# A change to a kernel

A Trainium2 kernel in raw Bass. Each change is traced through the code before it is run; then its result is given, and at the end why.

## The inputs

The reference program's inputs, by name, type and shape:

~~~text
x: float32 [1250, 512]
src: int32 [41250]
dst: int32 [41250]
edge_attr_8: float32 [41250, 8]
L0_gnn_ln_g: float32 [512]
L0_gnn_ln_b: float32 [512]
L0_gnn_Wq: float32 [512, 512]
L0_gnn_bq: float32 [512]
L0_gnn_Wk: float32 [512, 512]
L0_gnn_bk: float32 [512]
L0_gnn_Wv: float32 [512, 512]
L0_gnn_bv: float32 [512]
L0_gnn_W1: float32 [512, 512]
L0_gnn_b1: float32 [512]
L0_gnn_W2: float32 [512, 512]
L0_gnn_b2: float32 [512]
L0_mix_Wq: float32 [512, 512]
L0_mix_bq: float32 [512]
L0_mix_Wk: float32 [512, 512]
L0_mix_bk: float32 [512]
L0_mix_Wv: float32 [512, 512]
L0_mix_bv: float32 [512]
L0_mix_Wp: float32 [512, 512]
L0_mix_bp: float32 [512]
~~~

## The kernel

This version passes the check below. Parts that the changes do not touch are left out, as marked.

~~~python
import concourse.bass as bass
from concourse import mybir
from contextlib import ExitStack
F32 = mybir.dt.float32
BF16 = mybir.dt.bfloat16
I32 = mybir.dt.int32
U32 = mybir.dt.uint32
ALU = mybir.AluOpType
ACT = mybir.ActivationFunctionType
AX = mybir.AxisListType
N, D, H = 1250, 512, 8
HD = D // H
E = 41250
P = 128
NT = 10
NP = NT * P
LAST = N - (NT - 1) * P
KC = D // P
# ... lines 19 to 23 left out
QL = 125
CJ = 15
NCH = 22
# ... lines 27 to 34 left out
EMPTY = 1.2345678
# ... lines 36 to 45 left out
GT = E // QL
# ... lines 47 to 76 left out
        self.eng, self.sem, self.n = eng, sem, 0
# ... lines 78 to 80 left out
    def link(self, instruction):
        self.inc(instruction)
        self.eng.wait_ge(self.sem, self.n)
# ... lines 84 to 121 left out
def gps_layer(nc, x, src, dst, w_edge, ln_g, ln_b, Wq, bq, Wk, bk, Wv, bv, W1, b1, W2, b2,
              mWq, mbq, mWk, mbk, mWv, mbv, mWp, mbp, out):
    ctx = ExitStack()
    with ctx:
        ctx.enter_context(nc.allow_non_contiguous_dma(reason="columns of biases; rows of edges"))
        def sb(name, shape, dt=F32):
            return ctx.enter_context(nc.sbuf_tensor(name, shape, dt))
        def sem(name):
            return ctx.enter_context(nc.semaphore(name))
# ... lines 131 to 138 left out
        QT = sb("QT", [P, KC, NP])
        V = sb("V", [P, NT, D])
        QMN = sb("QMN", [P, KC * NP])
# ... lines 142 to 189 left out
        slot = [ar(2048 * i, 2048).rearrange("p (k n) -> p k n", k=KC) for i in range(4)]
        xnT = ar(8192, 5120).rearrange("p (k n) -> p k n", k=KC)
        x2T = [ar(13312 + 2048 * i, 2048).rearrange("p (k n) -> p k n", k=KC) for i in range(2)]
        ta = ar(17408, 2048).rearrange("p (t d) -> p t d", t=4)
        stg = [ar(19520 + 512 * i, 512) for i in range(2)]
        crow = ar(19520, P, 6 * KC)
        folds = [ar(19520 + 512 * i, 512) for i in range(2)]
        ball = ar(20488, 512)
        KM = [ar(13312 + 512 * i, 512) for i in range(2)]
        VM = [ar((14336, 19456)[i], 520).rearrange("p (h c) -> p h c", h=H) for i in range(2)]
        zK = ar(19976, 512)
        eK = ar(20488, 512)
        eQ = [ar(17408 + 1024 * i, 512) for i in range(2)]
        rQ = [ar(17920 + 1024 * i, 512) for i in range(2)]
        KVW = ar(8192, 2048).rearrange("p (k n) -> p k n", k=KC)
        W1T = ar(10240, 2048).rearrange("p (k n) -> p k n", k=KC)
        sWq, sWk, sWv, sMq = slot
        sMk, sMv, sMp, sW1 = slot[0], slot[1], slot[2], slot[3]
        sW2 = ar(14856, 2048).rearrange("p (k n) -> p k n", k=KC)
        W12 = slot[1]
        kvBD = ar(12288, 512).rearrange("p (k n) -> p k n", k=KC)
        kvT = ar(12800, 512).rearrange("p (k n) -> p k n", k=KC)
        ksE = ar(17408, KC * 32).rearrange("p (k h) -> p k h", k=KC)
        dT = ar(17952, NP)
        zN = ar(21032, NT * H).rearrange("p (t h) -> p t h", t=NT)
        zb = [ar(19520 + 512 * i, 512) for i in range(2)]
        iota_i = ar(20544, 330).bitcast(I32)
        steps1250 = ar(20874, 330)
        lists = ar(21204, 10 * SLOTS, QL).rearrange("p (i s) -> p i s", s=SLOTS)
        QM = QMN[:, :].rearrange("p (k n) -> p k n", k=KC)
        num = QMN[:, :].rearrange("p (t d) -> p t d", t=NT)
        key = QMN[0:QL, 0:NCH * WIN].rearrange("p (k w) -> p k w", w=WIN)
        r2B = QMN[:, 1760:3040]
        same = QMN[0:QL, 3040:3520].bitcast(BF16).rearrange("p (j h) -> p j h", j=CJ)
        loser = QMN[0:QL, 3520:3850].rearrange("p (k j) -> p k j", k=NCH)
        e1 = QMN[0:QL, 4000:4330]
        e2 = QMN[0:QL, 4330:4660]
        zeq = QMN[0:QL, 4330:4660].rearrange("p (k j) -> p k j", k=NCH)
        cell = QMN[0:QL, 4660:4990].rearrange("p (k j) -> p k j", k=NCH)
        oneslot = QMN[0:QL, 0:SLOTS * X].rearrange("p (s x) -> p s x", s=SLOTS)
        oc1 = QMN[0:QL, 4000:4160].rearrange("p (c s) -> p c s", c=NT)
        cum = QMN[0:QL, 4160:4320].rearrange("p (c s) -> p c s", c=NT)
        slm = QMN[0:QL, 4320:4480].rearrange("p (c s) -> p c s", c=NT)
        dmx = QMN[0:QL, 4480:4640].rearrange("p (c s) -> p c s", c=NT)
        tot = QMN[0:QL, 3040:3050]
        adj = QMN[0:QL, 3056:3066]
        sW = V[0:QL, 0:4, :].rearrange("p t d -> p (t d)")[:, 0:NCH * WIN].bitcast(I32).rearrange("p (k w) -> p k w", w=WIN)
# ... lines 237 to 243 stand in the diff
        PT = [[[half[2 * i + hh] for hh in range(2)] for i in range(4)] for half in (wide, wide, narrow)]
        Wt = [ar(15392, 4096).rearrange("p (d h) -> p d h", h=H), ar(4096, 4096).rearrange("p (d h) -> p d h", h=H)]
        sets = [[ar(a + 512 * hh, 512) for hh in range(2)] for a in (8192, 9216)] + [[bias_row[1 + hh][:, :] for hh in range(2)]] + [[ar(12288 + 512 * hh, 512) for hh in range(2)]]
        tight = [[ar(8192 + 672 * i + 336 * hh, 336) for hh in range(2)] for i in range(3)]
        ws = [sets, sets, [tight[0], tight[1], sets[2], tight[2]]]
        KVx = [ar(10240 + 1024 * i, 1024) for i in range(3)]
        KTx = [ar(13312 + 440 * i, 440).rearrange("p (k n) -> p k n", k=KC) for i in range(2)]
        pen = [ar(14192 + 256 * i, 256).bitcast(BF16) for i in range(2)]
        tb = ar(14704, 512)
        fo = payf[:, 0:512]
        te = ar(20544, 512)
        te_last, tb_last = ar(15392, 512), ar(15904, 512)
        tm = ar(20032, 512)
        y51 = ar(20544, 408).rearrange("p (t c) -> p t c", t=8)
        hot = ar(20960, 384).rearrange("p (t c) -> p t c", t=8)
        dig = ar(21344, 96).rearrange("p (t c) -> p t c", t=8)
        di = ar(21440, 96).bitcast(I32).rearrange("p (t c) -> p t c", t=8)
        g_src = ar(8192, GT, QL).bitcast(I32)
        g_dst = ar(8522, GT, QL).bitcast(I32)
        g_w = ar(8852, GT * H, QL)
        g_q = ar(11492, 512)
        g_kv = ar(12004, 1024, QL)
        g_st = ar(13028, SW)
        g_r = ar(13556, D + H, QL)
        g_b = ar(14076, H * QL, QL).rearrange("p (h e) -> p h e", h=H)
        g_pen = ar(15076, QL, QL)
        g_eq = ar(15201, QL, QL)
        g_of, g_last = ar(15326, 1, QL), ar(15327, 1, QL)
        g_sc, g_ws, g_tm, g_mn = (ar(15328 + 8 * i, H, QL) for i in range(4))
        g_df, g_ex = (ar(15360 + 16 * i, 16, QL) for i in range(2))
        g_prod = ar(19520, 512)
        g_new = ar(20032, SW, QL)
        g_o, g_d, g_wi = (ar(20560 + i, 1, QL).bitcast(U32) for i in range(3))
        g_rec = ar(20563, H)
        g_init = ar(20571, SW)
        bank = [ctx.enter_context(nc.psum_tensor(f"bank{i}", [P, 512], F32)) for i in range(8)]
        s_const = sem("consts_ready")
        s_zt = sem("empty_tile_ready")
        s_pad = sem("pads_ready")
        s_edges = sem("edges_loaded")
        s_x = [sem(f"x_loaded{j}") for j in range(3)]
        s_xb = sem("x_loaded_first_half")
        s_xpad = sem("x_padded")
        s_col = sem("columns_loaded")
        s_colp = sem("columns_turned")
        s_cols = sem("columns_ready")
        s_row = sem("rows_loaded")
        s_w4 = [sem(f"weights_loaded{i}") for i in range(4)]
        s_mk_l, s_mv_l, s_mp_l, s_w1_l, s_w2_l, s_b2_l, s_mbp_l = (sem(n) for n in (
            "mk_loaded", "mv_loaded", "mp_loaded", "w1_loaded", "w2_loaded", "b2_loaded", "mbp_loaded"))
        s_empty = [sem(f"emptied{i}") for i in range(4)]
        s_pay = [sem(f"weights_of_edges{i}") for i in range(4)]
        s_idx = sem("cells_ready")
        s_sc = [sem(f"scattered{i}") for i in range(2)]
        s_lists = sem("losers_listed")
        s_wx = sem("loser_weights")
        s_xs = sem("losers_scattered")
        s_tot = sem("loser_totals")
        s_base = sem("loser_bases")
        s_hot = sem("loser_slots_ready")
        s_xdp = sem("loser_destinations")
        s_xd = sem("loser_index_ready")
        s_viol = sem("violations_ready")
# ... lines 307 to 312 stand in the diff
        s_sq1 = sem("root1_ready")
        s_v2 = sem("var2_ready")
        s_sq2 = sem("root2_ready")
        s_r2 = sem("gain2_ready")
        s_r2p = sem("gain2_spread")
        s_r2b = sem("gain2_row_ready")
        s_xn = sem("normed")
        s_res = sem("residual_ready")
        s_tt = sem("transposed")
        s_ta = sem("transposes_taken")
        s_td = sem("inputs2_ready")
        s_pr = sem("projected")
        s_pf = [sem(f"projection_taken{i}") for i in range(4)]
        s_bp = sem("biases_folded")
        s_fq = sem("query_parts_copied")
        s_fk = sem("key_parts_copied")
        s_be = sem("biases_ready")
        s_krow = sem("k_rows_staged")
        s_kvst = [sem(f"kv_rows_stored{i}") for i in range(2)]
        s_vst = sem("v_rows_stored")
        s_mqn = sem("mix_q_min")
        s_mqe = sem("mix_q_parts")
        s_qm = sem("mix_q_ready")
        s_mkn = sem("mix_k_min")
        s_mke = sem("mix_k_exp")
        s_km = sem("mix_k_ready")
        s_kv = sem("mix_kv_summed")
        s_kve = sem("mix_kv_ready")
        s_z = sem("mix_z_ready")
        s_zb = sem("mix_z_copied")
        s_wl = [sem(f"tile_loaded{i}") for i in range(2)]
        s_laid = sem("mask_laid")
        s_pen = sem("mask_ready")
        s_s = [sem(f"scores_ready{i}") for i in range(4)]
        s_bk = [sem(f"bank_read{i}") for i in range(NB)]
        s_nm = sem("shift_ready")
        s_exp = sem("exp_ready")
        s_t = sem("probs_transposed")
        s_pv = sem("values_summed")
        s_vfa = sem("first_values_kept")
        s_vfd = sem("values_merged")
        s_df = sem("shift_change_ready")
        s_fo = sem("shift_factor_ready")
        s_r = sem("inverse_ready")
        s_fp = sem("factor_spread")
        s_rb = sem("inverse_copied")
        s_rp = sem("inverse_spread")
# ... lines 360 to 387 left out
        def view(ap, offset, dims):
            return bass.AP(tensor=ap.tensor, offset=offset, ap=[list(d) for d in dims])
        def scattered(eng, k):
            for i in range(2):
                n = (k + 1 - i) // 2
                if n > 0:
                    eng.wait_ge(s_sc[i], 16 * CJ * n)
        def taken(eng, what):
            r = PROJ_OF[what]
            eng.wait_ge(s_pf[r % 4], r // 4 + 1)
        def use(what):
            return bank[USE_OF[what] % NB][:, :]
        def read(what):
            return s_bk[USE_OF[what] % NB]
        def free(eng, what):
            r = USE_OF[what]
            if r >= NB:
                eng.wait_ge(s_bk[r % NB], r // NB)
        def gone(eng, what):
            r = USE_OF[what]
            eng.wait_ge(s_bk[r % NB], r // NB + 1)
        @block.sync
        def _(sp):
            tabz = w_tab.rearrange("(p r c) h -> p r (c h)", p=P, r=NT)
            wq = w_edge.rearrange("(k q j) h -> k q j h", k=NCH, q=QL)
            def load_edges():
                for a, to in ((src, sW), (dst, dW)):
                    sp.dma_start(to[:, 1:NCH, :], view(a, CE - HALO, ((CJ, QL), (CE, NCH - 1), (1, WIN)))).then_inc(s_edges, 16)
                    sp.dma_start(to[5:QL, 0, :], view(a, 5 * CJ - HALO, ((CJ, QL - 5), (1, WIN)))).then_inc(s_edges, 16)
                sp.wait_ge(s_pad, 2)
                for a, to in ((src, sW), (dst, dW)):
                    for q in range(5):
                        sp.dma_start(to[q:q + 1, 0, HALO - CJ * q:WIN], view(a, 0, ((1, 1), (1, CJ * (q + 1))))).then_inc(s_edges, 16)
            def empty(k):
                if k == 0:
                    sp.wait_ge(s_zt, 1)
                if k >= 4:
                    sp.wait_ge(s_empty[k % 4], emptied(k - 4))
                a = EDGE[k - 1] if k else 0
                n = (EDGE[k] - a) * H
                parts = PARTS[k]
                for i in range(parts):
                    b, m = a * H + n // parts * i, n // parts
                    sp.dma_start(tabz[:, :, b:b + m], ztile[:, 0:m].unsqueeze(1).to_broadcast([P, NT, m])).then_inc(s_empty[k % 4], 16)
            def load_weights_of_edges(k):
                if k > 4:
                    scattered(sp, max(k - RING + 1, (k - 3) * 5 // 8))
# ... lines 435 to 445 stand in the diff
                sp.wait_ge(s_pay[k % 4], 16 * (k // 4))
                load_weights_of_edges(k)
                empty(k)
            tabw = w_tab.rearrange("(t p c) h -> t p (c h)", p=P, c=COLS)
            def load_tile(w):
                g, c = w // NT, w % NT
                d0, n = GROUPS[g]
                if c == 0:
                    scattered(sp, READY[g])
                    if g == 2:
                        sp.wait_ge(s_xs, 16 * SLOTS)
                if w == 0:
                    sp.wait_ge(s_pr, PROJ_OF["kvw", KC - 1] + 1)
                if w >= 2:
                    sp.wait_ge(s_nm, 4 * (w - 1))
                sp.dma_start(Wt[w % 2][:, 0:n, :].rearrange("p d h -> p (d h)"), tabw[c, :, d0 * H:(d0 + n) * H]).then_inc(s_wl[w % 2], 16)
            def store(b):
                sp.wait_ge(s_fin, b + 1)
                c0, n = FIN[b]
                if b:
                    sp.dma_start(out[(NT - 1) * P:N, :], XRES[0:LAST, NT - 1, :]).then_inc(s_out, 16)
                    n -= 1
                sp.dma_start(out[c0 * P:(c0 + n) * P, :].rearrange("(t p) d -> p t d", p=P), XRES[:, c0:c0 + n, :]).then_inc(s_out, 16)
            sp.wait_ge(s_flag, 1)
            with sp.If(sp.value_load(flag[0:1, 0:1], min_val=0, max_val=P) > 0):
                scattered(sp, NCH - 1)
                sp.wait_ge(s_xs, 16 * SLOTS)
            for w in range(NW):
                load_tile(w)
            for b in range(2):
                store(b)
            sp.wait_ge(s_out, 48)
        @block.gpsimd
        def _(pool):
            pool.memset(ztile[:, :], EMPTY).then_inc(s_zt, 1)
            pool.memset(ident[:, :], 0.0).then_inc(s_const, 1)
            pool.memset(tri[:, :], 1.0).then_inc(s_const, 1)
            pool.memset(ones[:, :], 1.0).then_inc(s_const, 1)
            pool.memset(eps_c[:, :], EPS).then_inc(s_const, 1)
            pool.iota(iota_i[:, :], [[1250, 330]], base=1, channel_multiplier=0).then_inc(s_const, 1)
            pool.wait_ge(s_const, 5)
            pool.affine_select(out=ident[:, :], in_=ident[:, :], compare_op=ALU.not_equal, fill=1.0,
                               base=0, pattern=[[-1, P]], channel_multiplier=1).then_inc(s_const, 1)
            pool.affine_select(out=tri[:, :], in_=tri[:, :], compare_op=ALU.is_gt, fill=0.0,
                               base=0, pattern=[[1, QL]], channel_multiplier=-1).then_inc(s_const, 1)
            pool.tensor_copy(steps1250[:, :], iota_i[:, :]).then_inc(s_const, 1)
            pool.wait_ge(s_const, 8)
# ... lines 493 to 499 left out
            for k in range(NCH):
# ... lines 501 to 504 left out
                pool.wait_ge(s_idx, k + 1)
# ... lines 506 to 510 left out
            for j in range(SLOTS):
                pool.indirect_dma_start(out=wx[:, j, :], out_offset=None, in_=w_edge,
                                        in_offset=bass.IndirectOffsetOnAxis(ap=e_idx[:, j:j + 1], axis=0),
                                        bounds_check=E - 1, oob_is_err=False).then_inc(s_wx, 16)
# ... lines 515 to 519 left out
            def general():
# ... lines 521 to 524 left out
                pool.dma_start(g_w, w_edge.rearrange("(p t) h -> p (t h)", p=QL)).then_inc(s_gl, 16)
# ... lines 526 to 574 left out
                pool.indirect_dma_start(out=KVx[c % 3][0:X, :], out_offset=None, in_=kv_rows,
                                        in_offset=bass.IndirectOffsetOnAxis(ap=xd[:, c:c + 1], axis=0),
                                        bounds_check=N - 1, oob_is_err=False).then_inc(s_kvx[c % 3], 16)
            pool.wait_ge(s_lg, 1)
            for c in range(FIN[0][1]):
                pool.tensor_scalar(XRES[:, c, :], XRES[:, c, :], lr[:, 2, c:c + 1], lr[:, 3, c:c + 1], ALU.mult, ALU.add).then_inc(s_o, 1)
        @block.scalar
        def _(act):
            ch = Count(act, s_a)
            act.wait_ge(s_xpad, 1)
            def load_x(j):
                t0, n = PIECES[j]
                full = n if j < 2 else n - 1
                act.dma_start(XRES[:, t0:t0 + full, :], x[t0 * P:(t0 + full) * P, :].rearrange("(t p) d -> p t d", p=P)).then_inc(s_x[j], 16)
                if j == 2:
                    act.dma_start(XRES[0:LAST, NT - 1, :], x[(NT - 1) * P:N, :]).then_inc(s_x[j], 16)
            act.dma_start(XRES[:, 0:2, :], x[0:2 * P, :].rearrange("(t p) d -> p t d", p=P)).then_inc(s_xb, 16)
            act.dma_start(XRES[:, 2:4, :], x[2 * P:4 * P, :].rearrange("(t p) d -> p t d", p=P)).then_inc(s_x[0], 16)
            act.dma_start(sWq, wv(Wq)).then_inc(s_w4[0], 16)
            for i, a in enumerate((ln_g, ln_b, bq, bk, mbq, b1)):
                act.dma_start(crow[KC * i:KC * i + KC, :], a.rearrange("(k p) -> k p", p=P)).then_inc(s_col, 16)
            load_x(1)
            def roots(j):
                t0, n = PIECES[j]
                act.wait_ge(s_mvr, t0 + n)
                act.activation(sq[:, 0, t0:t0 + n], MV[:, t0:t0 + n, 1], ACT.Sqrt, bias=eps_c[:, :]).then_inc(s_sq1, 1)
                act.wait_ge(s_v2, j + 1)
                act.activation(sq[:, 1, t0:t0 + n], v2[:, t0:t0 + n], ACT.Sqrt, bias=eps_c[:, :]).then_inc(s_sq2, 1)
            def residual(j):
                t0, n = PIECES[j]
                for t in range(t0, t0 + n):
                    act.wait_ge(s_xn, t + 1)
                    act.activation(XRES[:, t, :], XRES[:, t, :], ACT.Identity, bias=shift[:, t:t + 1], scale=gain[:, t:t + 1]).then_inc(s_res, 1)
            def gain_row(j):
                t0, n = PIECES[j]
                act.wait_ge(s_r2p, j + 1)
                act.activation(r2B[:, t0 * P:(t0 + n) * P], bank[6][:, 0:n * P], ACT.Copy).then_inc(s_r2b, 1)
            def take_x(j):
                t0, n = PIECES[j]
                for k in range(KC):
                    tau = TAU_OF["x", j, k]
                    act.wait_ge(s_tt, tau + 1)
                    act.activation(xnT[:, k, t0 * P:(t0 + n) * P], bank[tau % 2][:, 0:n * P], ACT.Copy).then_inc(s_ta, 1)
            def take_q(j):
                t0, n = PIECES[j]
                for m in range(KC):
                    r = PROJ_OF["q", j, m]
# ... lines 622 to 627 stand in the diff
                        k_rows(K_BEHIND["q", j, m])
            def k_rows(t):
                tau = TAU_OF["k", t]
                r = rows_of(t)
                act.wait_ge(s_tt, tau + 1)
                if t >= 2:
                    act.wait_ge(s_kvst[t % 2], 16 * (t // 2))
                act.activation(stg[t % 2][0:r, :], bank[tau % 2][0:r, :], ACT.Copy).then_inc(s_ta, 1)
                act.wait_ge(s_ta, tau + 1)
                act.dma_start(kv_rows[t * P:t * P + r, 0:D], stg[t % 2][0:r, :]).then_inc(s_kvst[t % 2], 16)
                taken(act, ("v", t))
                act.dma_start(kv_rows[t * P:t * P + r, D:2 * D], V[0:r, t, :]).then_inc(s_vst, 16)
            roots(0)
            act.wait_ge(s_bp, 2)
            act.activation(folds[1], bank[5][:, :], ACT.Copy).then_inc(s_fk, 1)
            gain_row(0)
            take_x(0)
            act.dma_start(sWv, wv(Wv)).then_inc(s_w4[2], 16)
            roots(1)
            for i, a in enumerate((bv, mbk, mbv)):
                act.dma_start(bias_row[i][:, :], a.partition_broadcast(P)).then_inc(s_row, 16)
            load_x(2)
            act.dma_start(sMq, wv(mWq)).then_inc(s_w4[3], 16)
            residual(0)
            for j in range(3):
                take_q(j)
                if j < 2:
                    gain_row(j + 1)
                    take_x(j + 1)
                if j == 0:
                    roots(2)
                if j < 2:
                    residual(j + 1)
                for t in ((), (2, 3, 4, 5), (7, 8))[j]:
                    k_rows(t)
            act.wait_ge(s_pr, PROJ_OF["mq", 0, 0])
            act.dma_start(sMk, wv(mWk)).then_inc(s_mk_l, 16)
            act.dma_start(sMv, wv(mWv)).then_inc(s_mv_l, 16)
            act.dma_start(sMp, wv(mWp)).then_inc(s_mp_l, 16)
            act.mul(mqneg[:, :], cols[:, 4, :], -1.0).then_inc(s_a, 1)
            act.wait_ge(s_a, 1)
            def mix_q(j):
                t0, n = PIECES[j]
                for m in range(KC):
                    r = PROJ_OF["mq", j, m]
                    i = j * KC + m
                    act.wait_ge(s_pr, r + 1)
# ... lines 675 to 779 left out
            def normed():
                act.wait_ge(s_lg, 2)
                for c in range(FIN[1][0], NT):
                    act.activation(XRES[:, c, :], XRES[:, c, :], ACT.Identity, bias=lr[:, 3, c:c + 1], scale=lr[:, 2, c:c + 1]).then_inc(s_ol, 1)
# ... lines 784 to 829 left out
            normed()
        @block.tensor
        def _(pe):
# ... lines 833 to 1023 left out
            def general():
                for c in range(NT):
                    if c:
                        pe.wait_ge(s_g0, c + 1)
                    for k in range(KC):
                        last = nc.tensor.transpose(bank[0][:, k * P:(k + 1) * P], QT[:, k, c * P:(c + 1) * P], ident[:, :])
# ... lines 1030 to 1058 left out
            def scores(d):
# ... lines 1060 to 1065 left out
                for p in (2 * q, 2 * q + 1):
# ... lines 1067 to 1069 left out
                    qs = [QT[64 * hh:64 * hh + 64, p, c * P:(c + 1) * P] for hh in range(2)]
# ... lines 1071 to 1099 left out
            def values(u):
# ... lines 1101 to 1110 left out
                for i, (a, rws, t) in enumerate(bl):
                    for hh in range(2):
                        h = 2 * p + hh
                        v = V[0:rws, t, h * HD:(h + 1) * HD] if t is not None else KVx[c % 3][0:rws, D + h * HD:D + (h + 1) * HD]
# ... lines 1115 to 1145 left out
                w, q = d // 2, d % 2
                if d < ND:
                    scores(d)
                if q == 0 and 2 * NT <= w - 2 < NW - 1:
                    inverse(w - 2)
                if q == 1 and NT <= w - 1 < NW:
                    factor(w - 1)
                if d == ND + 1:
                    values(NU - 2)
                    values(NU - 1)
                    inverse(NW - 1)
                if q == 1 and 2 * NT <= w - 2 < NW:
                    ffn(w - 2)
                if q == 1 and 2 * NT <= w + 1 < NW:
                    loser_k(w + 1)
                if 1 <= d <= ND:
                    transposes(d - 1)
                if 2 <= d <= ND:
                    values(2 * d - 4)
                    values(2 * d - 3)
        @block.vector
        def _(dve):
            ch = Count(dve, s_d)
            v = nc.vector
            ch.link(v.memset(sW[0:5, 0, :], -1))
            v.memset(dW[0:5, 0, :], -1).then_inc(s_pad, 1)
            v.memset(pay[96:P, :, :, :], 0.0).then_inc(s_pad, 1)
            v.memset(XRES[96:P, NT - 1, :], 0.0).then_inc(s_xpad, 1)
            v.memset(idx[96:P, :, :], int(FAR))
            v.memset(viol[:, :], 0.0)
            v.memset(wx[:, :, :], 0.0)
            def edges():
                dve.wait_ge(s_edges, 16 * 14)
                v.tensor_copy(oc[:, :, :], sW[:, :, HALO:WIN])
                ch.link(v.tensor_copy(dc[:, :, :], dW[:, :, HALO:WIN]))
                v.scalar_tensor_tensor(out=key, in0=sW, scalar=float(N), in1=dW, op0=ALU.mult, op1=ALU.add)
                v.tensor_copy(dwin, dW)
                ch.link(v.scalar_tensor_tensor(out=cell, in0=oc[:, :, :], scalar=float(COLS), in1=dc[:, :, :], op0=ALU.mult, op1=ALU.add))
            def detect(k):
                span = view(key, key.offset + k * WIN + 1, (key.ap[0], (1, CJ), (1, HALO - 1)))
                ch.link(v.tensor_tensor(same, span, key[:, k, HALO:WIN].unsqueeze(2).to_broadcast([QL, CJ, HALO - 1]), ALU.is_equal))
                ch.link(v.tensor_reduce(loser[:, k, :], same, AX.X, ALU.max))
                ch.link(v.scalar_tensor_tensor(out=loser[:, k, :], in0=dc[:, k, :], scalar=float(AHEAD[k]), in1=loser[:, k, :], op0=ALU.is_ge, op1=ALU.max))
                v.scalar_tensor_tensor(out=idx[0:QL, k, :], in0=loser[:, k, :], scalar=FAR, in1=cell[:, k, :], op0=ALU.mult, op1=ALU.add).then_inc(s_idx, 1)
            def order_checks():
                ch.link(v.tensor_tensor(dtmp, dwin[:, :, HALO:WIN], dwin[:, :, HALO - 1:WIN - 1], ALU.is_lt))
                ch.link(v.tensor_reduce(viol[:, 1:2], dtmp, AX.XY, ALU.max))
# ... lines 1193 to 1200 stand in the diff
                ch.link(v.tensor_reduce(viol[:, 3:4], dtmp, AX.XY, ALU.max))
                for i in range(2):
                    ch.link(v.tensor_reduce(viol[:, 4 + i:5 + i], dc[:, READY[i]:NCH, :], AX.XY, ALU.min))
                    ch.link(v.tensor_scalar(viol[:, 4 + i:5 + i], viol[:, 4 + i:5 + i], float(GROUPS[i + 1][0]), None, ALU.is_lt))
            def moments(j):
                t0, n = PIECES[j]
                dve.wait_ge(s_xb if j == 0 else s_x[j], 32 if j == 2 else 16)
                for t in range(t0, t0 + n):
                    if t == 2:
                        dve.wait_ge(s_x[0], 16)
                    ch.link(v.bn_stats(stat[:, :], XRES[:, t, :]))
                    ch.inc(v.bn_aggr(MV[:, t, :], stat[:, :]))
                    dve.wait_ge(s_d, ch.n)
                v.memset(df[:, 0, 0:1], 0.0).then_inc(s_mvr, n)
                dve.wait_ge(s_sq1, j + 1)
                a, b = t0, t0 + n
                ch.link(v.reciprocal(r1[:, a:b], sq[:, 0, a:b]))
                ch.link(v.tensor_tensor(v2[:, a:b], r1[:, a:b], r1[:, a:b], ALU.mult))
                v.tensor_tensor(v2[:, a:b], v2[:, a:b], MV[:, a:b, 1], ALU.mult).then_inc(s_v2, 1)
                v.scalar_tensor_tensor(out=shift[:, a:b], in0=MV[:, a:b, 0], scalar=-1.0, in1=r1[:, a:b], op0=ALU.mult, op1=ALU.mult)
                ch.link(v.tensor_scalar(gain[:, a:b], r1[:, a:b], 1.0, None, ALU.add))
            def normed(j):
                t0, n = PIECES[j]
                if j:
                    dve.wait_ge(s_tt, TAU_OF["x", j - 1, KC - 1] + 1)
                for i in range(n):
                    t = t0 + i
                    v.tensor_scalar(ta[:, i, :], XRES[:, t, :], MV[:, t, 0:1], r1[:, t:t + 1], ALU.subtract, ALU.mult).then_inc(s_xn, 1)
                dve.wait_ge(s_sq2, j + 1)
                v.reciprocal(r2[:, t0:t0 + n], sq[:, 1, t0:t0 + n]).then_inc(s_r2, 1)
            def take_x(j):
                t0, n = PIECES[j]
                if j == 2:
                    dve.wait_ge(s_pr, PROJ_OF["v", 3] + 1)
                dve.wait_ge(s_r2b, j + 1)
                for k in range(KC):
                    tau = TAU_OF["x", j, k]
                    dve.wait_ge(s_ta, tau + 1)
                    v.scalar_tensor_tensor(out=x2T[j % 2][:, k, 0:n * P], in0=xnT[:, k, t0 * P:(t0 + n) * P], scalar=cols[:, 0, k:k + 1],
                                           in1=r2B[:, t0 * P:(t0 + n) * P], op0=ALU.mult, op1=ALU.mult).then_inc(s_td, 1)
            def fold_parts():
                dve.wait_ge(s_bp, 1)
                v.tensor_copy(folds[0], bank[7][:, :]).then_inc(s_fq, 1)
            def fold_sums():
                dve.wait_ge(s_bp, 3)
                ch.link(v.tensor_tensor(qbias[:, :], bank[7][:, 0:KC], cols[:, 2, :], ALU.add))
                v.tensor_scalar(qbias[:, :], qbias[:, :], SCALE, None, ALU.mult).then_inc(s_be, 1)
                v.tensor_tensor(kbias[:, :], bank[7][:, KC:2 * KC], cols[:, 3, :], ALU.add).then_inc(s_be, 1)
                dve.wait_ge(s_be, 2)
            def fold_row():
                dve.wait_ge(s_bp, 4)
                dve.wait_ge(s_row, 48)
                ch.link(v.tensor_tensor(bias_row[0][:, :], bank[7][:, :], bias_row[0][:, :], ALU.add))
            def take_k(j, m):
                t0, n = PIECES[j]
                a, b = t0 * P, min((t0 + n) * P, N)
                r = PROJ_OF["k", j, m]
                dve.wait_ge(s_pr, r + 1)
                v.tensor_scalar(KT[:, m, a:b], bank[2 + r % 4][:, 0:b - a], kbias[:, m:m + 1], None, ALU.add).then_inc(s_pf[r % 4], 1)
            def take_v(t):
                r = PROJ_OF["v", t]
                dve.wait_ge(s_pr, r + 1)
                v.tensor_tensor(V[:, t, :], bank[2 + r % 4][:, :], bias_row[0][:, :], ALU.add).then_inc(s_pf[r % 4], 1)
            dve.wait_ge(s_const, 14)
            v.tensor_copy(identb[:, :], ident[:, :])
            ch.link(v.tensor_reduce(fourth[:, :], ident[:, :].rearrange("p (k h) -> p h k", k=KC)[:, 0:H, :], AX.X, ALU.add))
            moments(0)
            normed(0)
            dve.wait_ge(s_colp, 1)
            v.tensor_copy(cols[:, :, :].rearrange("p i k -> p (i k)"), bank[7][:, 32:32 + 6 * KC]).then_inc(s_cols, 1)
            dve.wait_ge(s_cols, 1)
            fold_parts()
            take_x(0)
            fold_sums()
            moments(1)
# ... lines 1276 to 1307 stand in the diff
                ch.link(v.tensor_scalar(out_, out_, RNE, None, ALU.add))
                ch.link(v.tensor_scalar(out_, out_, RNE, None, ALU.subtract))
            flat = lambda a: a.rearrange("p k j -> p (k j)")
            for i, c in enumerate((dc, oc)):
                ch.link(v.tensor_tensor(e1, flat(c[:, :, :]), steps1250[0:QL, :], ALU.add))
                ch.link(v.tensor_tensor(e1, e1, flat(loser), ALU.mult))
                ch.link(v.max(top[:, i, 0:8], e1))
                ch.link(v.match_replace(e2, top[:, i, 0:8], e1, 0.0))
                ch.link(v.max(top[:, i, 8:16], e2))
            ch.link(v.tensor_reduce(viol[:, 7:8], flat(loser), AX.X, ALU.add))
            ch.link(v.tensor_scalar(viol[:, 7:8], viol[:, 7:8], float(SLOTS), None, ALU.is_gt))
            ok, rest, pf, dl, ol, tc_, chn, ei, sl, bad = (lists[:, i, :] for i in range(10))
            ch.link(v.tensor_scalar(ok, top[:, 0, :], 0.5, None, ALU.is_gt))
            ch.link(v.tensor_scalar(bad, ok, -1.0, -FAR, ALU.add, ALU.mult))
            ch.link(v.tensor_scalar(rest, top[:, 0, :], -1.0, None, ALU.add))
            whole(pf, rest, (N - 1) / 2, N)
            ch.link(v.scalar_tensor_tensor(out=dl, in0=pf, scalar=-float(N), in1=rest, op0=ALU.mult, op1=ALU.add))
            ch.link(v.tensor_scalar(rest, top[:, 1, :], -1.0, None, ALU.add))
            ch.link(v.scalar_tensor_tensor(out=ol, in0=pf, scalar=-float(N), in1=rest, op0=ALU.mult, op1=ALU.add))
            whole(chn, pf, (CJ - 1) / 2, CJ)
            whole(tc_, ol, (P - 1) / 2, P)
            ch.link(v.scalar_tensor_tensor(out=ei, in0=chn, scalar=float(CE - CJ), in1=pf, op0=ALU.mult, op1=ALU.add))
            ch.link(v.tensor_scalar(ei, ei, lane[0:QL, 0:1], None, ALU.add))
            v.tensor_tensor(e_idx[:, :], ei, bad, ALU.add).then_inc(s_lists, 1)
            ch.link(v.tensor_tensor(oc1, tc_.unsqueeze(1).to_broadcast([QL, NT, SLOTS]), iota[0:QL, 0:NT].unsqueeze(2).to_broadcast([QL, NT, SLOTS]), ALU.is_equal))
            ch.link(v.tensor_tensor(oc1, oc1, ok.unsqueeze(1).to_broadcast([QL, NT, SLOTS]), ALU.mult))
            ch.link(v.tensor_tensor_scan(flat(cum), flat(oc1), ones[:, 0:1].to_broadcast([QL, NT * SLOTS]), 0.0, ALU.add, ALU.mult))
            v.tensor_reduce(tot, oc1, AX.X, ALU.add).then_inc(s_tot, 1)
            dve.wait_ge(s_tot, 1)
            ch.link(v.tensor_tensor(adj, tot, cum[:, :, SLOTS - 1], ALU.subtract))
            ch.link(v.tensor_tensor(dmx, oc1, dl.unsqueeze(1).to_broadcast([QL, NT, SLOTS]), ALU.mult))
            dve.wait_ge(s_base, 1)
            ch.link(v.tensor_tensor(adj, bank[7][0:QL, 0:NT], adj, ALU.add))
            ch.link(v.tensor_reduce(viol[:, 8:9], bank[7][0:QL, 16:16 + NT], AX.X, ALU.max))
            ch.link(v.tensor_scalar(viol[:, 8:9], viol[:, 8:9], float(X), None, ALU.is_gt))
            ch.link(v.tensor_tensor(slm, cum, adj.unsqueeze(2).to_broadcast([QL, NT, SLOTS]), ALU.add))
            ch.link(v.tensor_tensor(slm, slm, oc1, ALU.mult))
            ch.link(v.tensor_reduce(sl, slm.rearrange("p c s -> p s c"), AX.X, ALU.add))
            ch.link(v.tensor_scalar(sl, sl, -1.0, None, ALU.add))
            ch.link(v.scalar_tensor_tensor(out=rest, in0=ol, scalar=float(COLS), in1=sl, op0=ALU.mult, op1=ALU.add))
            ch.link(v.tensor_scalar(rest, rest, float(N), None, ALU.add))
            v.tensor_tensor(w_idx[:, :], rest, bad, ALU.add).then_inc(s_lists, 1)
            v.tensor_tensor(oneslot, sl.unsqueeze(2).to_broadcast([QL, SLOTS, X]), iota[0:QL, 0:X].unsqueeze(1).to_broadcast([QL, SLOTS, X]), ALU.is_equal).then_inc(s_hot, 1)
            v.tensor_reduce(viol[:, 0:1], viol[:, 1:9], AX.X, ALU.max).then_inc(s_viol, 1)
            dve.wait_ge(s_xdp, 1)
            v.tensor_copy(xd[:, :], bank[7][0:X, 32:32 + NT]).then_inc(s_xd, 1)
            dve.wait_ge(s_flagp, 1)
# ... lines 1355 to 1428 left out
            def general():
# ... lines 1430 to 1442 left out
                with dve.Fori(0, GT) as i:
# ... lines 1444 to 1449 left out
                    gc.link(v.tensor_scalar(g_eq, bank[0][0:QL, 0:QL], g_of, None, ALU.is_equal))
# ... lines 1451 to 1493 left out
            def mask(w):
                n = GROUPS[w // NT][1]
                dve.wait_ge(s_wl[w % 2], 16 * (w // 2 + 1))
                v.tensor_scalar(pen[w % 2][:, 0:n], Wt[w % 2][:, 0:n, 0], EMPTY, -BIG, ALU.is_equal, ALU.mult).then_inc(s_pen, 1)
# ... lines 1498 to 1590 left out
            def digits(b):
# ... lines 1592 to 1610 left out
                ch.link(v.tensor_tensor(hb, iota[:, 0:16].unsqueeze(1).unsqueeze(1).to_broadcast([P, n, 2, 16]),
                                        dg[:, :, 9:11].unsqueeze(3).to_broadcast([P, n, 2, 16]), ALU.is_equal))
# ... lines 1613 to 1711 left out
~~~

## The check

Each version is built for the chip and then run in the instruction-level simulator with its race detector on. The run must end, and the outputs must be finite and agree with the reference within bounds. A version can fail by a data race, a semaphore race, a deadlock, NaN or inf, wrong values, a read of memory that it has not written, or a refusal by the build. The simulator fills memory that was never written with NaN and refuses most reads of bytes that still belong to an earlier tile.

## Change 1, to the kernel above

~~~diff
--- before.py
+++ after.py
@@ -237,7 +237,7 @@
         dW = V[0:QL, 4:8, :].rearrange("p t d -> p (t d)")[:, 0:NCH * WIN].bitcast(I32).rearrange("p (k w) -> p k w", w=WIN)
         dwin = KT[0:QL, 0:2, :].rearrange("p k n -> p (k n)")[:, 0:NCH * WIN].rearrange("p (k w) -> p k w", w=WIN)
         dtmp = QMN[0:QL, 4000:4330].rearrange("p (k j) -> p k j", k=NCH)
-        wchk = V[0:QL, 0:6, :].rearrange("p t d -> p (t d)")[:, 0:330 * H].rearrange("p (t h) -> p t h", h=H)
+        wchk = QT[0:QL, :, 4 * P:4 * P + 704]
         wide = [ar(a, 512) for a in (0, 512, 1024, 1536, 20544, 21056, 19520, 20032)]
         payf = pay[:, :, :, :].rearrange("p r j h -> p (r j h)")
         narrow = [ar(384 * i, 384) for i in range(5)] + [payf[:, 512:896], wide[6], payf[:, 896:1280]]
@@ -307,6 +307,7 @@
         s_flagp = sem("violations_summed")
         s_flag = sem("flag_ready")
         s_chk = sem("weights_to_check_loaded")
+        s_ck = sem("weights_checked")
         s_kvx = [sem(f"loser_rows_loaded{i}") for i in range(3)]
         s_d, s_a, s_p = sem("dve_chain"), sem("act_chain"), sem("pool_chain")
         s_mvr = sem("moments_ready")
@@ -435,11 +436,12 @@
                 sp.dma_start(pay[0:QL, k % RING, :, :], wq[k]).then_inc(s_pay[k % 4], 16)
             sp.dma_start(sWk, wv(Wk)).then_inc(s_w4[1], 16)
             load_edges()
+            rows = w_edge.rearrange("(p t) h -> p (t h)", p=QL)
+            sp.dma_start(wchk[:, 0:3, :], rows[:, 0:3 * 704].rearrange("p (m c) -> p m c", m=3)).then_inc(s_chk, 16)
+            sp.dma_start(wchk[:, 3, 0:528], rows[:, 3 * 704:E // QL * H]).then_inc(s_chk, 16)
             for k in range(3):
                 load_weights_of_edges(k)
                 empty(k)
-            sp.wait_ge(s_idx, 1)
-            sp.dma_start(wchk, w_edge.rearrange("(p t) h -> p t h", p=QL)).then_inc(s_chk, 16)
             load_weights_of_edges(3)
             empty(3)
             for k in range(4, NCH):
@@ -622,6 +624,8 @@
                     act.wait_ge(s_pr, r + 1)
                     if j == 0 and m == 0:
                         act.wait_ge(s_be, 1)
+                    if j == 1 and m == 0:
+                        act.wait_ge(s_ck, 1)
                     act.activation(QT[:, m, t0 * P:(t0 + n) * P], bank[2 + r % 4][:, 0:n * P], ACT.Identity,
                                    bias=qbias[:, m:m + 1], scale=SCALE).then_inc(s_pf[r % 4], 1)
                     if ("q", j, m) in K_BEHIND:
@@ -1193,8 +1197,11 @@
                 ch.link(v.tensor_tensor(dtmp, dwin[:, :, HALO:WIN], dwin[:, :, 0:CJ], ALU.is_equal))
                 ch.link(v.tensor_reduce(viol[:, 2:3], dtmp, AX.XY, ALU.max))
             def marker_check():
-                dve.wait_ge(s_chk, 16)
-                ch.link(v.tensor_scalar(zeq[:, :, :].rearrange("p k j -> p (k j)"), wchk[:, :, 0], EMPTY, None, ALU.is_equal))
+                dve.wait_ge(s_chk, 32)
+                z = zeq[:, :, :].rearrange("p k j -> p (k j)")
+                v.tensor_scalar(z[:, 0:264].rearrange("p (m t) -> p m t", m=3), wchk[:, 0:3, 0:704:H], EMPTY, None, ALU.is_equal)
+                v.tensor_scalar(z[:, 264:330], wchk[:, 3, 0:528:H], EMPTY, None, ALU.is_equal).then_inc(s_ck, 1)
+                dve.wait_ge(s_ck, 1)
                 ch.link(v.tensor_reduce(viol[:, 6:7], zeq, AX.XY, ALU.max))
             def place_checks():
                 ch.link(v.tensor_tensor(dtmp, dc[:, :, :], limits[0:QL, :].unsqueeze(2).to_broadcast([QL, NCH, CJ]), ALU.is_ge))
@@ -1276,32 +1283,42 @@
             normed(1)
             edges()
             detect(0)
-            detect(1)
             order_checks()
             for m in range(KC):
                 take_k(0, m)
-                detect(2 + m)
+            detect(1)
+            marker_check()
             moments(2)
             take_x(1)
             fold_row()
-            marker_check()
-            for t in range(4):
-                take_v(t)
-                if t == 1:
-                    normed(2)
-                detect(6 + t)
-            for m in range(KC):
+            take_v(0)
+            take_v(1)
+            normed(2)
+            detect(2)
+            take_v(2)
+            detect(3)
+            take_v(3)
+            for k in range(4, 10):
+                detect(k)
+            take_k(1, 0)
+            take_x(2)
+            for m in range(1, KC):
                 take_k(1, m)
-                detect(10 + m)
-            take_x(2)
+                detect(9 + m)
             for t in range(4, 8):
                 take_v(t)
-                detect(10 + t)
-            for m in range(KC):
-                take_k(2, m)
-                detect(18 + m)
-            for t in range(8, NT):
-                take_v(t)
+                detect(9 + t)
+            detect(17)
+            detect(18)
+            take_k(2, 0)
+            take_k(2, 1)
+            detect(19)
+            take_k(2, 2)
+            take_k(2, 3)
+            detect(20)
+            take_v(8)
+            detect(21)
+            take_v(9)
             place_checks()
             def whole(out_, in_, less, per):
                 ch.link(v.tensor_scalar(out_, in_, -less, 1.0 / per, ALU.add, ALU.mult))
~~~

### Trace

1. The diff, hunk by hunk.
 - `wchk` moves from V tiles 0 to 5 to `QT[0:QL, :, 512:1216]`, shape [125, 4, 704].
 - A new semaphore `s_ck` is added.
 - sync: two DMAs into `wchk` now follow `load_edges()`, and each adds 16 to `s_chk`. The old DMA and `sp.wait_ge(s_idx, 1)` before it are removed.
 - scalar: `take_q(1)` waits `s_ck` >= 1 before its first write.
 - vector: `marker_check` waits 32 and compares in two pieces into `z`. The second increments `s_ck`.
 - vector schedule: `detect`, `marker_check`, `take_x(2)`, `take_k` and `take_v` are reordered.

2. Shapes of the load. E // QL = 330, and 330 * 8 = 2640 floats per partition. The first DMA reads columns 0:2112 as [125, 3, 704] and writes `wchk[:, 0:3, :]`, the same shape. The second reads 2112:2640, 528 wide, and writes `wchk[:, 3, 0:528]`. 512 + 704 = 1216 lies within NP = 1280. The partition comes from dim 0 on the SBUF side and each last dim is contiguous. The type is float32, the default of `sb`. The operands close.

3. Does the marker land on head 0 of each edge? 704 / 8 = 88 with no remainder, so each plane starts on an edge. `0:704:H` gives 88 columns, and three planes give 264 results for `z[:, 0:264]`. `0:528:H` gives 66 for `z[:, 264:330]`. All 330 edges are covered once. Columns 528:704 of plane 3 are never loaded, and neither compare names them, so no NaN is read from there.

4. `s_chk` count. The printed increments are the two DMAs, 16 each, and the one wait is for 32. That is the sum of all increments, so it holds only when both have fully landed. The Trainium skill's DMA page warns that partial completions of two DMAs can fill a smaller count; a wait for the complete total is not met that way.

5. Who else owns the QT bytes? `take_q(0)` writes columns `t0 * P:(t0 + n) * P`. The loops `take_v` 0 to 3, 4 to 7 and 8 to 9 put PIECES at (0,4), (4,4), (8,2). Piece 0 is columns 0:512, disjoint from 512:1216. Piece 1 is 512:1024 and piece 2 is 1024:1280; both overlap. The first write of piece 1 stands behind `act.wait_ge(s_ck, 1)` at j == 1, m == 0, and piece 2 follows on the same engine. Printed reads of QT (general transposes, `scores`) use the projected queries, after all `take_q` writes. Aliases in the left-out declarations cannot be judged.

6. Does `s_ck` cover both compares? Only the second carries the increment. Vector is a strict FIFO engine by the skill's PSUM page, and the first compare is ahead of it. The waited increment comes from the later instruction's completion, so both have read `wchk` and written `z`. The reduce then waits `s_ck` >= 1. This is also the semaphore that the Vector page names among the cures for a same-engine read after write. `zeq` is QMN 4330:4660, `dtmp` 4000:4330 and `cell` 4660:4990: disjoint.

7. The removed `s_idx` wait. It protected sW and dW in V, which the old `wchk` overwrote. The new DMA leaves V alone. Did it also protect `load_weights_of_edges(3)`? That writes `pay[0:QL, 3 % RING]`. The overlapping memset of `pay[96:P]` is ordered by `sp.wait_ge(s_pad, 2)` inside `load_edges`. `payf` reaches column 1280 and a slot is 120 wide, so RING is at least 11 and slot 3 is fresh. `empty(3)` uses `s_empty[3]` for the first time. Closed.

8. V without the old marker load. `take_v(0)` overwrites sW on Vector. The reads of sW and dW are in `edges()`, whose last instruction is a `ch.link`, and `detect` reads only `key`, `dc` and `cell`. KT: `dwin` is read by `order_checks`, every instruction linked, and still precedes `take_k(0, 0)`. Both overlaps close.

9. Is every `detect` run once and in order, since `s_idx` is a plain count? The new order is 0, 1, 2, 3, then 4 to 9, then 9+m = 10, 11, 12, then 9+t = 13, 14, 15, 16, then 17, 18, 19, 20, 21. That is 22, ascending. `take_k` covers 3 x 4 pieces and `take_v` covers 0 to 9, each in the former relative order, so the `s_pf` bank turns keep their sequence.

10. Can scalar and vector block each other through `s_ck`? `marker_check` follows `take_k(0, 3)` and `detect(1)`. It needs `s_chk`, issued on sync right after the edges, and key projections of piece 0, which need nothing from `take_q(1)`. Scalar reaches `take_q(1)` after `roots(2)`, and `moments(2)` on Vector needs only `roots(2)`. No cycle.

11. sync waits on scatters. For k = 5, (5-3)*5//8 = 1 scatter, needing `detect(0)`; for k = 7 it is 2, needing `detect(1)`; for k = 21 it is 11, needing up to `detect(10)`. No Vector step up to `place_checks` waits on a sync DMA beyond the edges and `s_chk`, so later detects only delay the stream.

12. The moved `take_x(2)`. It now sits after `take_k(1, 0)` and before `take_k(1, 1)`. It writes `x2T[0]`, whose last readers are guarded by `PROJ_OF["v", 3] + 1`. It waits `s_r2b` >= 3, from `gain_row(2)` after `take_q(1)`, and `s_ta` from scalar's `take_x(2)`. Neither scalar step waits for a key of piece 1, and `normed(2)` has already run.
 Could PE sit at a projection that needs `k(1, 1)` taken before it transposes x piece 2? With four banks and order q, k, v per piece, k(1, 0..3) need only the q(1) banks, v4 needs k(1, 0) taken, and v5 is the first to need k(1, 1). A cycle needs those transposes, or the PE work that `gain_row(2)` waits for through `s_r2p`, placed after v5. The PE order is left out. Scalar drains them before k rows 4 and 5, which suggests an early place but does not prove it.

13. The late detects against QMN reuse. `detect(20)` and `detect(21)` now follow `take_k(2, 2)`, so PE may begin mixer projections sooner. Would a QM write hit `key` at QMN 0:1760? Vector itself writes `oneslot` into QMN 0: and `e1` at 4000 after every detect, in both versions, so whatever orders QM must already lie later than `detect(21)`. `gain_row(2)` writes QMN 2784:3040, clear of `key`, `same` and `loser`.

14. Weighing. The riskiest new access is the marker load over QT columns 512:1216; `act.wait_ge(s_ck, 1)` before the first write of piece 1 closes it, with `s_chk` >= 32 on the reading side. The one residue is a deadlock if PE transposes x piece 2, or does the work that `gain_row(2)` waits for, after v5, which no printed line shows. Counts, shapes and overlaps all close, so the forecast is a pass.

Verdict before the run: it passes the check (chance of passing: 87 in 100).

### Result

The version passed the check. It also gave the right result on a Trainium2 chip.

## Why change 1 passed

A near version failed with a data race:

~~~text
RaceCondition: Single-core race (core 0)
WRITE(V) without proper synchronization with prior op WRITE(V) that updates weights_to_check_loaded to 16, but this WRITE only waited on weights_to_check_loaded >= 0. The prior op is SDMA packets on HWDGE queue of SP (qSPDynamicHW) engines 0,1,2,3,4 (#22 on engine 0).
Prior Instruction I-77 :  SP DMACopy wait:S[cells_ready]>=1 out=[dt.float32@V_set:[[5120, 125], [1, 2640]]] in=[dt.float32@in_edge_attr_8_dram_set:[[2640, 125], [1, 2640]]] queue=qSPDynamicHW mode=Copy oob_is_err=True cce_op=AluOpType.bypass single_packet=False ant_dge_precooked=True  update:S[weights_to_check_loaded]+=16
[cut]
~~~

From that version to this one (the hunks that bear on the fault; one other is left out):

~~~diff
--- before.py
+++ after.py
@@ -238,5 +238,5 @@
         dwin = KT[0:QL, 0:2, :].rearrange("p k n -> p (k n)")[:, 0:NCH * WIN].rearrange("p (k w) -> p k w", w=WIN)
         dtmp = QMN[0:QL, 4000:4330].rearrange("p (k j) -> p k j", k=NCH)
-        wchk = V[0:QL, 0:6, :].rearrange("p t d -> p (t d)")[:, 0:330 * H].rearrange("p (t h) -> p t h", h=H)
+        wchk = QT[0:QL, :, 4 * P:4 * P + 704]
         wide = [ar(a, 512) for a in (0, 512, 1024, 1536, 20544, 21056, 19520, 20032)]
         payf = pay[:, :, :, :].rearrange("p r j h -> p (r j h)")
@@ -436,9 +437,10 @@
             sp.dma_start(sWk, wv(Wk)).then_inc(s_w4[1], 16)
             load_edges()
+            rows = w_edge.rearrange("(p t) h -> p (t h)", p=QL)
+            sp.dma_start(wchk[:, 0:3, :], rows[:, 0:3 * 704].rearrange("p (m c) -> p m c", m=3)).then_inc(s_chk, 16)
+            sp.dma_start(wchk[:, 3, 0:528], rows[:, 3 * 704:E // QL * H]).then_inc(s_chk, 16)
             for k in range(3):
                 load_weights_of_edges(k)
                 empty(k)
-            sp.wait_ge(s_idx, 1)
-            sp.dma_start(wchk, w_edge.rearrange("(p t) h -> p t h", p=QL)).then_inc(s_chk, 16)
             load_weights_of_edges(3)
             empty(3)
@@ -623,4 +625,6 @@
                     if j == 0 and m == 0:
                         act.wait_ge(s_be, 1)
+                    if j == 1 and m == 0:
+                        act.wait_ge(s_ck, 1)
                     act.activation(QT[:, m, t0 * P:(t0 + n) * P], bank[2 + r % 4][:, 0:n * P], ACT.Identity,
                                    bias=qbias[:, m:m + 1], scale=SCALE).then_inc(s_pf[r % 4], 1)
@@ -1194,6 +1198,9 @@
                 ch.link(v.tensor_reduce(viol[:, 2:3], dtmp, AX.XY, ALU.max))
             def marker_check():
-                dve.wait_ge(s_chk, 16)
-                ch.link(v.tensor_scalar(zeq[:, :, :].rearrange("p k j -> p (k j)"), wchk[:, :, 0], EMPTY, None, ALU.is_equal))
+                dve.wait_ge(s_chk, 32)
+                z = zeq[:, :, :].rearrange("p k j -> p (k j)")
+                v.tensor_scalar(z[:, 0:264].rearrange("p (m t) -> p m t", m=3), wchk[:, 0:3, 0:704:H], EMPTY, None, ALU.is_equal)
+                v.tensor_scalar(z[:, 264:330], wchk[:, 3, 0:528:H], EMPTY, None, ALU.is_equal).then_inc(s_ck, 1)
+                dve.wait_ge(s_ck, 1)
                 ch.link(v.tensor_reduce(viol[:, 6:7], zeq, AX.XY, ALU.max))
             def place_checks():
@@ -1276,10 +1283,10 @@
             normed(1)
             edges()
-            take_k(0, 0)
-            take_k(0, 1)
             detect(0)
-            take_k(0, 2)
+            order_checks()
+            for m in range(KC):
+                take_k(0, m)
             detect(1)
-            take_k(0, 3)
+            marker_check()
             moments(2)
             take_x(1)
@@ -1290,10 +1297,7 @@
             detect(2)
             take_v(2)
-            order_checks()
+            detect(3)
             take_v(3)
-            for k in range(3, 7):
-                detect(k)
-            marker_check()
-            for k in range(7, 10):
+            for k in range(4, 10):
                 detect(k)
             take_k(1, 0)
~~~

The easiest break is the marker load landing in storage that a projection is about to fill. It now targets `wchk = QT[0:QL, :, 4 * P:4 * P + 704]`, columns 512 to 1215. `take_q(0)` stays in columns 0 to 511, and `take_q(1)` first stands at `act.wait_ge(s_ck, 1)`. `s_ck` is raised by the second compare, behind the first on Vector's FIFO, and both follow `dve.wait_ge(s_chk, 32)`, the full total of two DMAs.

The near version loaded `wchk` into V after `cells_ready` >= 1, but ran `take_v(0)` to `take_v(3)` before `marker_check()`, the holder of the only printed `s_chk` wait. The message shows this: a WRITE(V) that waited only for `weights_to_check_loaded` >= 0, against I-77 writing 2640 floats on 125 partitions. The second instruction is cut off; it is likely `take_v(0)`. The kernel before the change also used V, but there `marker_check()` preceded every `take_v`.

The message supplies the deciding rule, and the Trainium skill's DMA page agrees: only the full completion count shows that the data landed. The near version also ran `take_k(0, 0)` over `dwin` before `order_checks()` read it. The passing version restores that order; the effect on values was not run.

The trace in hindsight. The forecast was right. Step 5 decided it, with steps 4 and 6 on the two counts and step 8 on V and `dwin`.

False steps:
- Step 8, "`detect` reads only `key`, `dc` and `cell`": it also reads `same` and `loser`.
- Step 10, "needs only `roots(2)`": `moments(2)` also waits for `s_x[2]` >= 32.
- Step 13, "now follow `take_k(2, 2)`": both already did; the change puts `detect(20)` after `take_k(2, 3)` and `detect(21)` after `take_v(8)`.

Step 12 guessed at left-out PE order, step 13 inferred left-out ordering for QMN, and step 5 left hidden aliases open. The pass settles the step 12 deadlock doubt and shows no race from the other two in the simulator; the chip run gave the right result.

To carry over. When consumers are reordered around a load into borrowed storage, check that every later writer of those bytes stands behind a wait that covers both the load's full count and its last reader. Do this for the old home and for the new one.
